# A change to a kernel

A Trainium2 kernel in raw Bass. Each change is traced through the code before it is run; then its result is given, and at the end why.

## The inputs

From the reference program:

~~~python
kernel_name = 'mk_decoder_postln_d2_seqx_r2_49fa31'
~~~

The reference program's inputs, by name, type and shape:

~~~text
x: float32 [2, 2048, 512]
ctx_1024: float32 [2, 77, 512]
L0_attn_A: float32 [512, 16, 16]
L0_attn_Bp: float32 [512, 16]
L0_attn_Cp: float32 [512, 16]
L0_attn_Dp: float32 [512]
L0_attn_Wg: float32 [512, 512]
L0_attn_bg: float32 [512]
L0_attn_gamma: float32 [512]
L0_attn_beta: float32 [512]
L0_xattn_Wk: float32 [512, 512]
L0_xattn_Wv: float32 [512, 512]
L0_xattn_bv: float32 [512]
L0_xattn_Wq: float32 [512, 512]
L0_xattn_bq: float32 [512]
L0_xattn_Wo: float32 [512, 512]
L0_xattn_bo: float32 [512]
L0_ffn_w_gate: float32 [1536, 512]
L0_ffn_w_up: float32 [1536, 512]
L0_ffn_w_down: float32 [512, 1536]
L1_attn_in_proj_w: float32 [2048, 512]
L1_attn_conv_w: float32 [1024, 1, 4]
L1_attn_conv_b: float32 [1024]
L1_attn_x_proj_w: float32 [33, 1024]
L1_attn_dt_proj_w: float32 [1024, 1]
L1_attn_dt_proj_b: float32 [1024]
L1_attn_A_log: float32 [16]
L1_attn_D: float32 [1024]
L1_attn_out_proj_w: float32 [512, 1024]
L1_attn_ln_g: float32 [1024]
L1_attn_ln_b: float32 [1024]
L1_xattn_Wq: float32 [512, 512]
L1_xattn_bq: float32 [512]
L1_xattn_Wk: float32 [512, 512]
L1_xattn_bk: float32 [512]
L1_xattn_Wv: float32 [512, 512]
L1_xattn_bv: float32 [512]
L1_xattn_Wo: float32 [512, 512]
L1_xattn_bo: float32 [512]
L1_ffn_rhs: float32 [512, 512]
~~~

## The kernel

This version passes the check below. Parts that the changes do not touch are left out, as marked.

~~~python
from contextlib import ExitStack
import numpy as np
import concourse.bass as bass
from concourse import mybir
ALU = mybir.AluOpType
ACT = mybir.ActivationFunctionType
AX = mybir.AxisListType
F32 = mybir.dt.float32
BF16 = mybir.dt.bfloat16
I16 = mybir.dt.int16
B, L, D = 2, 2048, 512
T = B * L
# ... lines 13 to 57 left out
def front_stage(nc, x_t, wg_t, bg, xgp, ac_pk, b_pk, dp_pk, e0, mask, ident, keep, hp_d, ctx_t, cw, ffn_w, ffn_t):
    HB = G // GB
    NS = 4
# ... lines 61 to 69 left out
    with ExitStack() as ctx:
# ... lines 71 to 380 left out
        def _(dve):
# ... lines 382 to 408 left out
            def turn(i, m, u):
                dve.wait_ge(p_bd[u], 1 + i * SQ + m + 1)
                if m == 0:
                    dve.wait_ge(sq[u], 1 + i * SQ)
                nc.vector.transpose(tbd[:, u].rearrange("p g n -> p (g n)"), pbd[:, u].rearrange("p g n -> p (g n)")).then_inc(t_bd[u], 1)
# ... lines 414 to 433 left out
            for c, (i, m, u) in enumerate(STEPS):
# ... lines 435 to 438 left out
                turn(i, m, u)
# ... lines 440 to 444 left out
def ssm_stage(nc, xgp, keep, hp_d, ygp):
# ... lines 446 to 450 left out
    with ExitStack() as ctx:
# ... lines 452 to 535 left out
        def _(dve):
            def turn(i):
                for u in range(2):
                    dve.wait_ge(bex[u], 1 + i + 1)
                    dve.wait_ge(vmm[u], 1 + i)
                    nc.vector.transpose(rg[:, u].rearrange("p g n -> p (g n)"), be[:, u].rearrange("p g n -> p (g n)")).then_inc(rgd[u], 1)
            turn(0)
            for i in range(NP):
# ... lines 544 to 554 left out
                if i + 1 < NP:
                    turn(i + 1)
# ... lines 557 to 1404 left out
NS = 16
# ... lines 1406 to 1747 left out
                nc.vector.tensor_scalar(slow[:], slow[:], -1.0, 1e-30, ALU.mult, ALU.max).then_inc(nok, 1)
                dve.wait_ge(ak, 5)
                nc.vector.tensor_tensor(vb[:, 0], vb[:, 0], vb[:, 1], ALU.max).then_inc(ak, 1)
                dve.wait_ge(nok, 6)
                nc.vector.reciprocal(slow[:], slow[:]).then_inc(nok, 1)
                dve.wait_ge(ak, 6)
                nc.vector.tensor_tensor(vb[:, 0], vb[:, 0], bd[:], ALU.add).then_inc(ak, 1)
                dve.wait_ge(ak, 7)
                nc.vector.tensor_scalar(vb[:, 0], vb[:, 0], 40.0, None, ALU.min).then_inc(bv, 1)
            def bounds():
                dve.wait_ge(nok, 7)
                dve.wait_ge(bl, 3)
                nc.vector.tensor_scalar(eb[:], vb[:, 1], 1.00001, 1e-4, ALU.mult, ALU.max).then_inc(ak, 1)
                dve.wait_ge(ak, 8)
                nc.vector.tensor_scalar(eb[:], eb[:], 10.0, None, ALU.min).then_inc(ak, 1)
                dve.wait_ge(ak, 9)
                nc.vector.scalar_tensor_tensor(out=hb_[:, 0], in0=eb[:], scalar=slow[:, 0:1], in1=um[:], op0=ALU.add, op1=ALU.mult).then_inc(ak, 1)
                nc.vector.tensor_tensor(hb_[:, 1], eb[:], um[:], ALU.mult).then_inc(ak, 1)
                dve.wait_ge(ak, 11)
                nc.vector.tensor_reduce(viol[:, 0:2], hb_[:], AX.X, ALU.max).then_inc(ak, 1)
                dve.wait_ge(ak, 12)
                nc.vector.tensor_scalar(viol[:, 0:1], viol[:, 0:1], r3[:, 2:3], 99.9, ALU.mult, ALU.is_gt).then_inc(ak, 1)
                nc.vector.tensor_scalar(viol[:, 1:2], viol[:, 1:2], r3[:, 2:3], 9.99, ALU.mult, ALU.is_gt).then_inc(ak, 1)
                nc.vector.tensor_scalar(viol[:, 2:3], fast[:], -1.999, None, ALU.is_lt).then_inc(ak, 1)
                dve.wait_ge(ak, 15)
                nc.vector.tensor_reduce(vm[:], viol[:], AX.X, ALU.max).then_inc(vt, 1)
            def softplus(m, c):
                dve.wait_ge(ex, 1 + m * CB + c + 1)
                dve.wait_ge(dst[m % 2][c], 1 + m // 2 * 16)
                dve.wait_ge(wk, 1 + (m - 2) * CB + c + 1)
                nc.vector.tensor_scalar(Wm[:, m % 2, c], E[:, c], 1.0, 1.0, ALU.mult, ALU.add).then_inc(p1v, 1)
                dve.wait_ge(*after(m, c, p1, p1v))
                nc.vector.tensor_scalar(Wm[:, m % 2, c], Wm[:, m % 2, c], 1.0, -1.0, ALU.mult, ALU.add).then_inc(w1v, 1)
                dve.wait_ge(*after(m, c, w1, w1v))
                nc.vector.tensor_tensor(E[:, c], E[:, c], Wm[:, m % 2, c], ALU.subtract).then_inc(r0v, 1)
                dve.wait_ge(*after(m, c, r0, r0v))
                dve.wait_ge(rl, 1 + m * CB + c + 1)
                nc.vector.tensor_tensor(V[:, m % 2, c], V[:, m % 2, c], E[:, c], ALU.add).then_inc(pt1v, 1)
            def times_u(l, c):
                dve.wait_ge(dtk, 1 + l * CB + c + 1)
                dve.wait_ge(uok, 1 + l * CB + c + 1)
                nc.vector.tensor_tensor(V[:, l % 2, c], Wm[:, l % 2, c], u[:, l % 2, c], ALU.mult).then_inc(wkv, 1)
            for n in range(NB):
                m, l = n - 1, n - 2
                if n == NB // B:
                    dve.wait_ge(cv, 1 + (n - 1) * CB)
                    nc.vector.memset(xi[:, n % 2, :, 0:3], 0.0).then_inc(halo, 1)
                for c in range(CB):
                    conv(n, c)
                    if l >= 0 and c == 0:
                        dts(l, (0, 1))
                        dts(l, (2, 3))
                        dts(l, (4, 5))
                    if l >= 0 and c == 1:
                        dts(l, (6, 7))
                    if m >= 0 and c in (3, 4):
                        largest_u(m, c - 3)
                    if m >= 0 and c == 5:
                        extremes(m)
            for c in range(0, CB, 2):
                dts(NB - 2, (c, c + 1))
            largest_u(NB - 1, 0)
            largest_u(NB - 1, 1)
            extremes(NB - 1)
            gather_bounds()
            softplus(NB - 1, 1)
            spread_bounds()
            softplus(NB - 1, 3)
            bounds_of_dt()
            softplus(NB - 1, 5)
            softplus(NB - 1, 7)
            for c in range(CB):
                dts(NB - 1, (c,))
                if on_dve(NB - 1, c):
                    times_u(NB - 1, c)
                if c == 3:
                    bounds()
            dve.wait_ge(bt, 3)
            nc.vector.tensor_reduce(flag[:], ps[0:1, 0, 0:P], AX.X, ALU.max).then_inc(vt, 1)
            dve.wait_ge(vt, 3)
# ... lines 1828 to 1835 stand in the diff
    CPB = NCH // B
    NU_ = NCH * CB * NS
# ... lines 1838 to 1844 stand in the diff
    with ExitStack() as ctx:
        s = Scope(nc, ctx, "sc")
        idn = s.sb("idn", [P, P])
        Bm, Cm = s.sb("Bm", [P, NS, TC]), s.sb("Cm", [P, NZ, TC])
        dt, w = s.sb("dt", [P, 2, TC]), s.sb("w", [P, 2, TC])
        X = s.sb("X", [P, RX, TC])
        Z = s.sb("Z", [P, RZ, TC])
        H = s.sb("H", [P, RH, TC])
        hT = s.sb("hT", [P, 2, TQ, P])
        cr, ct = s.sb("cr", [NS, TC]), s.sb("ct", [P, 2, TQ, NS])
        xz, wz, zo = s.sb("xz", [P, KD, TB]), s.sb("wz", [P, KD, P]), s.sb("zo", [P, TB])
        yo = s.sb("yo", [P, TC])
        hc = s.sb("hc", [P, CU])
        tmp = s.sb("tmp", [P, 1])
        fi = s.sb("fi", [1, 1], I32)
        A = s.ps("A", [P, 2, TC])
        yp = s.ps("yp", [P, TC])
        zp = s.ps("zp", [P, TB])
        tp = s.ps("tp", [P, TB])
        cst, f3, ex, db, sn, cd, yev, yst, zm, zev, zst, seen, crd, ctm, ctk, tc = [
            s.sem(n) for n in ("cst", "f3", "ex", "db", "sn", "cd", "yev", "yst", "zm", "zev", "zst", "seen", "crd", "ctm", "ctk", "tc")]
        cp, hcs, te = s.sem("cp", free=NP), s.sem("hcs", free=8), s.sem("te", free=2 * NE)
        mm = s.sem("mm", free=NS)
        bb = [s.sem(f"bb{n}") for n in range(NS)]
        cc = [s.sem(f"cc{n}") for n in range(NS) if n not in ON_PE]
        din = [s.sem(f"din{n}") for n in range(2)]
        xin, wzi = [[s.sem(f"{n}{q}") for q in range(KD)] for n in ("xin", "wzi")]
        s.start()
        block = ctx.enter_context(nc.Block())
        def place(k):
            i, c, n = k // CU, k // NS % CB, k % NS
            return i, c, n
        def on_pool(n):
            return n in ON_POOL
        def on_pe(n):
            return n in ON_PE
        def on_dve(n):
            return not (on_pool(n) or on_pe(n))
        def pooled(k):
            return k // NS * NP + sum(m < k % NS for m in ON_POOL)
        def turned(k):
            return k // NS * NE + sum(m < k % NS for m in ON_PE)
        def on_own(k):
            return k - pooled(k) - turned(k)
        def zed(k):
            return k - turned(k)
        def turned_before(k):
            at = turned(k) - 2
            return at // NE * NS + ON_PE[at % NE]
        def slot(n):
            return sorted(ON_POOL + ON_PE).index(n) % RH
        def same_slot(k):
            users = [m for m in sorted(ON_POOL + ON_PE) if slot(m) == slot(k % NS)]
            p = users.index(k % NS) - 1
            return (k // NS + p // len(users)) * NS + users[p]
        def added(k):
            j, n = divmod(k, NS)
            at = {m: (m + (LAG_PE if on_pe(m) else LAG_POOL if on_pool(m) else LAG_OWN), on_pe(m), on_pool(m)) for m in range(NS)}
            return j * NS + sum(at[m] <= at[n] for m in range(NS))
        def same_z(k):
            users = [m for m in range(NS) if not on_pe(m) and zed(m) % RZ == zed(k % NS) % RZ]
            p = users.index(k % NS) - 1
            return (k // NS + p // len(users)) * NS + users[p]
        def ci(n):
            return n - sum(m < n for m in ON_PE)
        def carried(k):
            i, _, _ = place(k)
            return i // CPB * CU + (k % CU + 1 if i % CPB == 0 else CU)
        UZ = 8
        NT = NU_ // UZ
        @block.sync
        def _(sp):
            sp.dma_start(idn[:], ident).then_inc(cst, 16)
            def load_dt_w(j):
                i, c = divmod(j, CB)
                cols = slice(i * TC, (i + 1) * TC)
                sp.dma_start(dt[:, j % 2], dt_d[c * P:(c + 1) * P, cols]).then_inc(din[j % 2], 16)
                sp.dma_start(w[:, j % 2], w_d[c * P:(c + 1) * P, cols]).then_inc(din[j % 2], 16)
            def load_b_c(i, n):
                cols = slice(i * TC, (i + 1) * TC)
                sp.dma_start(Bm[:, n], xd_d[1 + n:2 + n, cols].partition_broadcast(P)).then_inc(bb[n], 16)
                if not on_pe(n):
                    sp.dma_start(Cm[:, ci(n)], xd_d[1 + NS + n:2 + NS + n, cols].partition_broadcast(P)).then_inc(cc[ci(n)], 16)
            def load_rows(i):
                sp.dma_start(cr[:], xd_d[1 + NS:1 + 2 * NS, i * TC:(i + 1) * TC]).then_inc(crd, 16)
            def load_xz(t, q):
                sp.dma_start(xz[:, q], xt_d[q * P:(q + 1) * P, t // CB * TB:(t // CB + 1) * TB]).then_inc(xin[q], 16)
            def load_wz(t, q):
                c = t % CB
                sp.dma_start(wz[:, q], win_t[q * P:(q + 1) * P, DI + c * P:DI + (c + 1) * P]).then_inc(wzi[q], 16)
            load_dt_w(0)
            load_rows(0)
            for n in range(NS):
                load_b_c(0, n)
                if n < KD:
                    load_xz(0, n)
                    load_wz(0, n)
            load_dt_w(1)
            for k in range(NU_):
                i, c, n = place(k)
                j, t, q = k // NS, k // UZ, k % UZ - KD
                if n == 0 and j and j + 1 < NCH * CB:
                    sp.wait_ge(ex, 1 + j * NS)
                    sp.wait_ge(db, 1 + j * NS)
                    load_dt_w(j + 1)
                if n == 0 and c == CB - 2 and i + 1 < NCH:
                    sp.wait_ge(ctm, 1 + (i + 1) * TQ)
                    load_rows(i + 1)
                if c == CB - 1 and i + 1 < NCH:
                    if on_pool(n):
                        sp.wait_ge(cp, 1 + NP + pooled(k) + 1)
                    elif on_pe(n):
                        sp.wait_ge(db, 1 + k + 1)
                    else:
                        sp.wait_ge(cd, 1 + on_own(k) + 1)
                    load_b_c(i + 1, n)
                if q >= 0 and t + 1 < NT:
                    sp.wait_ge(zm, 1 + t * KD + q + 1)
                    load_wz(t + 1, q)
                    if (t + 1) % CB == 0:
                        load_xz(t + 1, q)
                if k % UZ == UZ - 1:
                    sp.wait_ge(zev, 1 + t + 1)
                    sp.dma_start(z_d[t % CB * P:(t % CB + 1) * P, t // CB * TB:(t // CB + 1) * TB], zo[:]).then_inc(zst, 16)
            sp.wait_ge(zst, 1 + NT * 16)
        @block.gpsimd
        def _(pool):
            def products(k):
                i, c, n = place(k)
                j = k // NS
                pool.wait_ge(bb[n], 1 + (i + 1) * 16)
                pool.wait_ge(din[j % 2], 1 + (j // 2 + 1) * 32)
                if k >= RX:
                    pool.wait_ge(sn, 1 + k - RX + 1)
                nc.gpsimd.tensor_tensor(X[:, k % RX], Bm[:, n], w[:, j % 2], ALU.mult).then_inc(db, 1)
            def outputs(k):
                i, _, n = place(k)
                pool.wait_ge(sn, 1 + k + 1)
# ... lines 1983 to 1990 stand in the diff
        def _(act):
            def decay(k):
                _, _, n = place(k)
                j = k // NS
                act.wait_ge(din[j % 2], 1 + (j // 2 + 1) * 32)
                if k > 1 and on_dve((k - 2) % NS):
                    act.wait_ge(hcs, 9 + carried(k - 2))
                nc.scalar.activation(A[:, k % 2], dt[:, j % 2], ACT.Exp, scale=keepA[:, n:n + 1]).then_inc(ex, 1)
            def carry(k):
                i, _, n = place(k)
                if not on_dve(n):
                    act.wait_ge(sn, 1 + k + 1)
                    last = H[:, slot(n), TC - 1:TC]
                else:
                    act.wait_ge(cd, 1 + on_own(k) + 1)
                    last = A[:, k % 2, TC - 1:TC]
                if i % CPB == 0:
                    nc.scalar.copy(hc[:, k % CU:k % CU + 1], last).then_inc(hcs, 1)
            def columns(i):
                act.wait_ge(ctm, 1 + (i + 1) * TQ)
                if i > 1:
                    act.wait_ge(tc, 1 + (i - 1) * CB * NE * TQ)
                nc.scalar.copy(ct[:, i % 2].rearrange("p b n -> p (b n)"), tp[:, 0:TQ * NS]).then_inc(ctk, 1)
            def turn(k, h):
                i, _, n = place(k)
                act.wait_ge(te, 1 + 2 * NE + turned(k) * 2 + h + 1)
                if turned(k) > 1:
                    act.wait_ge(mm, 1 + NS + added(turned_before(k)))
                act.wait_ge(ctk, 1 + i + 1)
                for b in range(TQ // 2):
                    q = h * (TQ // 2) + b
                    nc.scalar.activation(hT[:, turned(k) % 2, q], tp[:, b * P:(b + 1) * P], ACT.Copy, scale=ct[:, i % 2, q, n:n + 1]).then_inc(tc, 1)
            def store(j):
                i, c = divmod(j, CB)
                act.wait_ge(mm, 1 + NS + (j + 1) * NS)
                act.wait_ge(yst, 1 + j * 16)
                nc.scalar.copy(yo[:], yp[:]).then_inc(yev, 1)
                act.wait_ge(yev, 1 + j + 1)
                act.dma_start(y_d[c * P:(c + 1) * P, i * TC:(i + 1) * TC], yo[:]).then_inc(yst, 16)
            def keep_z(t):
                act.wait_ge(zm, 1 + (t + 1) * KD)
                act.wait_ge(zst, 1 + t * 16)
                nc.scalar.copy(zo[:], zp[:]).then_inc(zev, 1)
            decay(0)
            decay(1)
            columns(0)
            for k in range(NU_):
                i, c, n = place(k)
                carry(k)
                if k + 2 < NU_:
# ... lines 2041 to 2050 stand in the diff
                    store(k // NS - 1)
            turn(NU_ - 2, 1)
            store(NU_ // NS - 1)
            act.wait_ge(yst, 1 + NU_ // NS * 16)
        @block.tensor
        def _(pe):
            pe.wait_ge(cst, 17)
            def rows(i, k):
                pe.wait_ge(crd, 1 + (i + 1) * 16)
                pe.wait_ge(tc, 1 + turned(k) * TQ)
                for b in range(TQ):
                    nc.tensor.transpose(tp[:, b * NS:(b + 1) * NS], cr[:, b * P:(b + 1) * P], idn[0:NS, 0:NS]).then_inc(ctm, 1)
            def turn(k, h):
                pe.wait_ge(sn, 1 + k + 1)
                pe.wait_ge(tc, 1 + turned(k) * TQ + h * (TQ // 2))
                pe.wait_ge(ctk, 1 + min(NCH, 1 + (k + NS) // CU))
                for b in range(TQ // 2):
                    last = nc.tensor.transpose(tp[:, b * P:(b + 1) * P], H[:, slot(k % NS), h * TB + b * P:h * TB + (b + 1) * P], idn[:])
                last.then_inc(te, 1)
            def fold(k):
                pe.wait_ge(tc, 1 + turned(k) * TQ + TQ)
                for b in range(TQ):
                    last = nc.tensor.matmul(yp[:, b * P:(b + 1) * P], hT[:, turned(k) % 2, b], idn[:], start=False,
                                            stop=(k % NS == ON_PE[-1] and b % (TQ // 2) == TQ // 2 - 1), is_transpose=True)
                last.then_inc(mm, 1)
            def add(k):
                _, _, n = place(k)
                if on_pool(n):
                    pe.wait_ge(cp, 1 + NP + pooled(k) + 1)
                else:
                    pe.wait_ge(cd, 1 + on_own(k) + 1)
                if n == FIRST:
                    pe.wait_ge(yev, 1 + k // NS)
                for e in range(TC // TB):
                    last = nc.tensor.matmul(yp[:, e * TB:(e + 1) * TB], idn[:], Z[:, zed(n) % RZ, e * TB:(e + 1) * TB], start=(n == FIRST), stop=False)
                last.then_inc(mm, 1)
            def gate(t, q):
                pe.wait_ge(xin[q], 1 + (t // CB + 1) * 16)
                pe.wait_ge(wzi[q], 1 + (t + 1) * 16)
                if q == 0:
                    pe.wait_ge(zev, 1 + t)
                nc.tensor.matmul(zp[:], wz[:, q], xz[:, q], start=(q == 0), stop=(q == KD - 1)).then_inc(zm, 1)
# ... lines 2093 to 2102 stand in the diff
                    add(k - LAG_OWN)
                if LAG_PE <= k < NU_ + LAG_PE and on_pe((k - LAG_PE) % NS):
                    fold(k - LAG_PE)
                if LAG_POOL <= k < NU_ + LAG_POOL and on_pool((k - LAG_POOL) % NS):
                    add(k - LAG_POOL)
                if k < NU_ and k % UZ < KD:
                    gate(k // UZ, k % UZ)
        @block.vector
        def _(dve):
            nc.vector.tensor_copy(fi[:], flag[:]).then_inc(f3, 1)
            dve.wait_ge(f3, 2)
            nc.vector.sem_inc(seen)
            clips = dve.value_load(fi[0:1, 0:1], min_val=0, max_val=1)
            with dve.If(clips == 0):
                for k in range(NU_):
                    i, _, n = place(k)
                    a, h = A[:, k % 2], A[:, k % 2]
                    first = i % CPB == 0
                    dve.wait_ge(ex, 1 + k + 1)
                    dve.wait_ge(db, 1 + k + 1)
                    if not on_dve(n):
                        h, p = H[:, slot(n)], same_slot(k)
                        if on_pool(p % NS):
                            dve.wait_ge(cp, 1 + NP + pooled(p) + 1)
                        else:
                            dve.wait_ge(te, 1 + 2 * NE + 2 * turned(p) + 2)
                        dve.wait_ge(hcs, 9 + (carried(p) if p >= 0 else 0))
                    if not first:
                        dve.wait_ge(hcs, 9 + i // CPB * CU + k % CU + 1)
                    nc.vector.tensor_tensor_scan(h, a, X[:, k % RX], 0.0 if first else hc[:, k % CU:k % CU + 1], ALU.mult, ALU.add).then_inc(sn, 1)
                    if on_dve(n):
                        dve.wait_ge(sn, 1 + k + 1)
                        dve.wait_ge(mm, 1 + NS + (added(same_z(k)) if same_z(k) >= 0 else 0))
                        dve.wait_ge(cc[ci(n)], 1 + (i + 1) * 16)
                        nc.vector.tensor_tensor(Z[:, zed(n) % RZ], a, Cm[:, ci(n)], ALU.mult).then_inc(cd, 1)
            with dve.If(clips == 1):
                with dve.Fori(0, B) as b:
                    for r in range(CPB):
                        with dve.Fori(0, CB) as c:
                            for n in range(NS):
                                j = (b * CPB + r) * CB + c
                                k = j * NS + n
                                a, x = A[:, n % 2], X[:, n % RX]
                                h = a if on_dve(n) else H[:, slot(n)]
                                dve.wait_ge(ex, 1 + k + 1)
                                dve.wait_ge(db, 1 + k + 1)
                                if not on_dve(n) and on_pool(same_slot(n) % NS):
                                    dve.wait_ge(cp, 1 + NP + j * NP + pooled(same_slot(n)) + 1)
                                elif not on_dve(n):
                                    dve.wait_ge(te, 1 + 2 * NE + j * 2 * NE + 2 * turned(same_slot(n)) + 2)
                                if r == 0:
                                    dve.wait_ge(hcs, 2 + b * CU + c * NS + n)
                                else:
                                    dve.wait_ge(hcs, 9 + b * CU + CU)
                                nc.vector.sem_inc(seen)
                                nc.vector.tensor_scalar(a, a, EXP_LOW, None, ALU.max)
                                nc.vector.tensor_scalar(x, x, 10.0, -10.0, ALU.min, ALU.max)
                                dve.drain()
                                if r == 0:
                                    nc.vector.tensor_scalar(h[:, 0:1], x[:, 0:1], 100.0, -100.0, ALU.min, ALU.max)
                                else:
                                    nc.vector.scalar_tensor_tensor(out=tmp[:], in0=a[:, 0:1], scalar=hc[:, bass.ds(c * NS + n, 1)], in1=x[:, 0:1], op0=ALU.mult, op1=ALU.add)
                                    dve.drain()
                                    nc.vector.tensor_scalar(h[:, 0:1], tmp[:], 100.0, -100.0, ALU.min, ALU.max)
                                with dve.Fori(1, TC) as t:
                                    dve.drain()
                                    nc.vector.scalar_tensor_tensor(out=tmp[:], in0=a[:, bass.ds(t, 1)], scalar=h[:, bass.ds(t - 1, 1)], in1=x[:, bass.ds(t, 1)], op0=ALU.mult, op1=ALU.add)
                                    dve.drain()
                                    nc.vector.tensor_scalar(h[:, bass.ds(t, 1)], tmp[:], 100.0, -100.0, ALU.min, ALU.max)
                                dve.drain().then_inc(sn, 1)
                                if on_dve(n):
                                    dve.wait_ge(sn, 1 + k + 1)
                                    dve.wait_ge(mm, 1 + NS + j * NS + added(same_z(n)))
                                    dve.wait_ge(cc[ci(n)], 1 + (b * CPB + r) * 16 + 16)
                                    nc.vector.sem_inc(seen)
                                    nc.vector.tensor_tensor(Z[:, zed(n) % RZ], a, Cm[:, ci(n)], ALU.mult).then_inc(cd, 1)
def outer_stage(nc, ln_g, ln_b, skip, wout_t, y_d, u_d, z_d, x3_d, x4_d, hand, ident, wq, bq, bo):
    with ExitStack() as ctx:
        s = Scope(nc, ctx, "ou")
        mean = s.sb("mean", [P, P])
# ... lines 2183 to 2423 left out
def final_stage(nc, x4_d, hand, wo_, rhs_t, keep, out_d):
# ... lines 2425 to 2428 left out
    with ExitStack() as ctx:
# ... lines 2430 to 2507 left out
        def _(pe):
# ... lines 2509 to 2537 left out
            def turn(n, a):
                pe.wait_ge(prn, 1 + n * NU + a + 1)
                for j in range(KD):
                    if a == 3 and n + 1 < NB:
                        pe.wait_ge(qe, 1 + (n + 1) * KD + j + 1)
                    elif a:
                        pe.wait_ge(pte, 1 + n * NU * KD + (a - 1) * KD + j + 1)
                    elif n:
                        pe.wait_ge(res, 1 + (n - 1) * NU + j + 1)
                    else:
                        pe.wait_ge(qe, 1 + j + 1)
                    for h in range(HB4):
                        last = nc.tensor.transpose(big[0:LC, j, h * P:(h + 1) * P], pr[:, a, j * HB4 + h], idn[:])
                    last.then_inc(ptr, 1)
# ... lines 2552 to 2606 left out
            for n in range(NB + 1):
# ... lines 2608 to 2612 left out
                if n < NB:
                    turn(n, 0)
                    turn(n, 1)
                    turn(n, 2)
                    if n + 1 < NB:
                        queries(n + 1)
                    turn(n, 3)
# ... lines 2620 to 2967 left out
~~~

## The check

Each version is built for the chip and then run in the instruction-level simulator with its race detector on. The run must end, and the outputs must be finite and agree with the reference within bounds. A version can fail by a data race, a semaphore race, a deadlock, NaN or inf, wrong values, a read of memory that it has not written, or a refusal by the build. The simulator fills memory that was never written with NaN and refuses most reads of bytes that still belong to an earlier tile.

## Change 1, to the kernel above

~~~diff
--- before.py
+++ after.py
@@ -1828,8 +1828,8 @@
 I32 = mybir.dt.int32
 EXP_LOW = 2.0611536224385579e-09
 TC = 1024
-ON_POOL = (5, 11)
-ON_PE = (0, 2, 4, 6, 8, 10, 12, 14)
+ON_POOL = (6, 13)
+ON_PE = (0, 2, 3, 5, 7, 9, 10, 12, 14)
 LATE = 3
 def scan_stage(nc, keepA, flag, ident, win_t, dt_d, w_d, xd_d, xt_d, y_d, z_d):
     NCH = T // TC
@@ -1838,7 +1838,7 @@
     CU = CB * NS
     NP, NE = len(ON_POOL), len(ON_PE)
     ND, NZ = NS - NP - NE, NS - NE
-    RX, RZ, RH = 4, 4, 5
+    RX, RZ, RH = 4, 4, 6
     LAG_OWN, LAG_PE, LAG_POOL = 2, 3, 3
     TQ = TC // P
     FIRST = min(n for n in range(NS) if n not in ON_POOL + ON_PE)
@@ -1983,8 +1983,9 @@
                 pool.wait_ge(cc[ci(n)], 1 + (i + 1) * 16)
                 pool.wait_ge(mm, 1 + NS + (added(same_z(k)) if same_z(k) >= 0 else 0))
                 nc.gpsimd.tensor_tensor(Z[:, zed(n) % RZ], H[:, slot(n)], Cm[:, ci(n)], ALU.mult).then_inc(cp, 1)
-            for k in range(NU_):
-                products(k)
+            for k in range(NU_ + 3):
+                if k < NU_:
+                    products(k)
                 if k >= 3 and on_pool((k - 3) % NS):
                     outputs(k - 3)
         @block.scalar
@@ -2041,10 +2042,10 @@
                     decay(k + 2)
                 if k % UZ == KD:
                     keep_z(k // UZ)
+                if on_pe((k - 2) % NS) and k > 1:
+                    turn(k - 2, 1)
                 if on_pe((k - 1) % NS) and k > 0:
                     turn(k - 1, 0)
-                if on_pe((k - 2) % NS) and k > 1:
-                    turn(k - 2, 1)
                 if n == 0 and c == CB - 1 and i + 1 < NCH:
                     columns(i + 1)
                 if n == LATE - 1 and k >= NS:
@@ -2093,10 +2094,10 @@
             rows(0, 0)
             for k in range(NU_ + LATE):
                 i, c, n = place(k)
+                if 1 < k <= NU_ + 1 and on_pe((k - 2) % NS):
+                    turn(k - 2, 1)
                 if 0 < k <= NU_ and on_pe((k - 1) % NS):
                     turn(k - 1, 0)
-                if 1 < k <= NU_ + 1 and on_pe((k - 2) % NS):
-                    turn(k - 2, 1)
                 if k < NU_ and n == 0 and c == CB - 1 and i + 1 < NCH:
                     rows(i + 1, k)
                 if LAG_OWN <= k < NU_ + LAG_OWN and on_dve((k - LAG_OWN) % NS):
~~~

### Trace

1. Hunks in order.
 - Constants: ON_POOL=(6,13), and ON_PE has nine entries with adjacent pairs 2,3 and 9,10. This moves NE/NZ, `cc`, `te`, the H and Z slots, and `hT` parity.
 - `RH` goes 5→6 (`H`).
 - The pool loop runs three trips longer, with `products` guarded.
 - ACT: `turn(k-2,1)` now precedes `turn(k-1,0)` (`tp`, `hT`, `tc`).
 - PE: the same swap (`tp`, `te`).

2. Space. NZ goes 8→7, so `Cm` loses 4 KiB per partition. `H` gains 4 KiB. The net is zero and PSUM is unchanged.

3. Do the adjacent pairs keep `tp` ordered? PE iteration 3 issues turn(2,0). Iteration 4 issues turn(2,1), then turn(3,0). Iteration 5 issues turn(3,1). The waits `1 + turned(k) * TQ + h * (TQ // 2)` are 9, 13, 17, 21. ACT follows the same order, giving `tc` 13, 17, 21, 25 and waiting on `te` 22, 23, 24, 25 from a start of 19. Each whole-bank rewrite follows four finished ACT reads. The old order would have placed turn(3,0) ahead of turn(2,1); the swap matches the counts.

4. Can PE iteration 4 hang? turn(3,0) needs ACT turn(2,1) in ACT iteration 4. That comes after carry(4) and keep_z(0). carry(4) needs DVE product 4, whose `mm` wait is the initial 17. keep_z(0) needs gate(0,3), issued in PE iteration 3. For 9,10, carry(11) needs `mm` for add(1), long issued. Neither closes a cycle.

5. `hT` reuse. ACT turn(3) waits for fold(0), turn(5) for fold(2), turn(10) for fold(7), turn(12) for fold(9), turn(16) for fold(12). Each gap is at least 3, so the fold at before+3 precedes PE turn at k+1. NE=9 is odd, but both writer and fold use the global `turned(k) % 2`, so the parity carries across groups.

6. `added`. PE order by iteration is 1,0,2,4,3,5,6,8,7,9,11,10,12,13,15,14. The key sorts own before pe or pool at a tie, and the code issues the own `add` first. A pe/pool tie cannot arise, since both lags are 3. FIRST=1 starts at iteration 3 before fold(0). Fold 14 is last, matching `stop` on `ON_PE[-1]`. The next group starts at 19, past 17, after `yev` from store in ACT iteration 18. ACT's store is behind turn(16,1), whose PE half is in iteration 18, so it is reachable.

7. Z slots: {1,11}, {4,13}, {6,15}, {8}. DVE write 15 waits `mm` ≥ 17+7, meaning add(6) done. Pool write 22 waits for add(15). Pool write 13 waits for add(4). Each overwritten product has already been consumed.

8. H slots: {0,9}, {2,10}, {3,12}, {5,13}, {6,14}, {7}. For negative predecessors, the `cp` waits are at most 3 against an initial 3, and the `te` waits at most 19 against 19. Scan 13 waits for both halves of 5; scan 21 waits `cp` for 13. ACT's read is covered by `carried(p)`.

9. Does the clip branch's looser `2 + b * CU + c * NS + n` miss a carry? It guarantees only carry(k-8), while 9→16 and 12→19 are seven apart. DVE also waits `ex` for decay(k). Decay(13) waited on the `hcs` of carry(11), covering 9; decay(17) waited on carry(15), covering 12. These precede on ACT, whose queue the Trainium skill (ScalarE/VectorE/GpSimdE queues, PSUM page) calls strict FIFO. The question closes.

10. Pool tail. The last pooled index is NU_-3, so outputs runs at k=NU_, inside NU_+3; `products` stops at NU_-1. The old range would have missed it.

11. SP against pool. In the last c, n=13, SP waits `cp`, which sits after products of the next group's n=0. That needs `bb[0]` for i+1, loaded at n=0, and `din` for j+1, loaded at that group's n=0. Products there also wait sn of index 12, which DVE reaches. gate(1,3) at PE 11 needs wz loaded by SP at k=7. No cycle forms. Reloading B and C after `cp`, `db` or `cd` follows every reader.

12. `rows(i+1)` at n=0 comes after turn(14,1), waits all `tc`, and the next turn waits `ctk`. ACT `columns` also follows turn(14,1). The tail `turn(NU_ - 2, 1)` still fits, as 14 is on PE and 15 is not. A[k%2] is rewritten only after carry(k)'s `sn` or `cd` wait.

13. Forecast: no fault found. The riskiest new access is turn(3,0) overwriting `tp` right behind turn(2,1). It is closed by `pe.wait_ge(tc, 1 + turned(k) * TQ + h * (TQ // 2))` together with the swapped order on both engines. Arithmetic is the same sum in another order, so values should stay within bounds.

Verdict before the run: it passes the check (chance of passing: 91 in 100).

### Result

The version passed the check. It also gave the right result on a Trainium2 chip.

## Why change 1 passed

A near version deadlocked:

~~~text
DeadlockException: Deadlock detected!
simulate(): machine quiescent with 37 timeline(s) still parked — deadlock:
  core 0 I-27395: parked on SemWait { wait: SyncWait { sync_type: semaphore, id: 119, ant_name: Some("sc_mm"), wait_mode: sem_ge_imm, wait_value: Some(529), wait_reg: None }, receive_overhead_ns: 4 }
  core 0 I-35589: parked on SemWait { wait: SyncWait { sync_type: semaphore, id: 116, ant_name: Some("sc_cp"), wait_mode: sem_ge_imm, wait_value: Some(67), wait_reg: None }, receive_overhead_ns: 29 }
[cut]
~~~

From that version to this one:

~~~diff
--- before.py
+++ after.py
@@ -1984,6 +1984,7 @@
                 pool.wait_ge(mm, 1 + NS + (added(same_z(k)) if same_z(k) >= 0 else 0))
                 nc.gpsimd.tensor_tensor(Z[:, zed(n) % RZ], H[:, slot(n)], Cm[:, ci(n)], ALU.mult).then_inc(cp, 1)
-            for k in range(NU_):
-                products(k)
+            for k in range(NU_ + 3):
+                if k < NU_:
+                    products(k)
                 if k >= 3 and on_pool((k - 3) % NS):
                     outputs(k - 3)
~~~

The place most easily broken is the end of the Pool queue. `outputs(k - 3)` runs three trips behind `products(k)`. `ON_POOL = (6, 13)` puts the last pooled index at 509 when `NU_` is 512 (4 chunks, `CB` 8, `NS` 16), so its product belongs to trip 512. `range(NU_ + 3)` reaches that trip, and `if k < NU_:` keeps `products` from running past its data.

The near version, with `range(NU_)`, stopped at trip 511. Its message fits exactly. The wait on `sc_cp` for 67 is `1 + NP + pooled(k) + 1` with `NP` 2 and `pooled(509)` = 63, most likely PE's `add(509)`. `cp` starts at 3 and then gets only 63 increments, ending at 66. The wait on `sc_mm` for 529 is `1 + NS + (j + 1) * NS` with j = 31, most likely the last `store`, which needs every `add` and `fold` behind the stuck one.

The kernel before the change also used `range(NU_)`, but its last pooled state was 11: index 507, product at trip 510, inside the range.

The deciding rule comes from the code: a lagged consumer needs trips up to its last index plus its lag, or a tail call after the loop such as ACT's `turn(NU_ - 2, 1)`. The message confirms it.

The trace in hindsight. The forecast was right. Step 10 decided it: last pooled index `NU_-3` = 509, product at trip `NU_` = 512, which the old range omits. Recounted: `te` waits 22 to 25 and `tc` waits 9, 13, 17, 21 in step 3; the PE order in step 6; slots in steps 7 and 8; the seven-apart pairs 9→16 and 12→19 in step 9. The starting counts 3 and 19 in step 8 rest on the left-out `Scope`, and the `sc_cp` value fits the first. The pass settles the order of the adjacent turns and the absence of a cycle for the branch that the run took; whether the clip branch ran is not shown.

To carry over. When a change moves which indices go to an engine whose work is issued a fixed number of trips late, take the last such index, add the lag, and check that the loop still reaches that trip.
